# A change to a kernel

A Trainium2 kernel in raw Bass. Each change is traced through the code before it is run; then its result is given, and at the end why.

## The inputs

From the reference program:

~~~python
kernel_name = 'mk_adaln_ffn_d1_seqx_r4_1088e7'
~~~

The reference program's inputs, by name, type and shape:

~~~text
x: float32 [64, 64, 512]
itok_B_0_7: int32 [64]
L0_cond_weights: float32 [8, 64, 64]
L0_ffn_gate_w: float32 [8, 512]
L0_ffn_expert_fc1: float32 [8, 352, 512]
L0_ffn_expert_fc2: float32 [8, 352, 512]
L0_ffn_expert_proj: float32 [8, 512, 352]
L0_ffn_shared_fc1: float32 [1408, 512]
L0_ffn_shared_fc2: float32 [1408, 512]
L0_ffn_shared_proj: float32 [512, 1408]
L0_ffn_shared_gate_w: float32 [1, 512]
~~~

## The kernel

This version passes the check below. Parts that the changes do not touch are left out, as marked.

~~~python
from contextlib import ExitStack
import concourse.bass as bass
from concourse import mybir
ALU = mybir.AluOpType
ACT = mybir.ActivationFunctionType
AX_X = mybir.AxisListType.X
F32 = mybir.dt.float32
F32R = mybir.dt.float32r
BF16 = mybir.dt.bfloat16
I32 = mybir.dt.int32
U32 = mybir.dt.uint32
P = 128
BATCH, CIN, C = 64, 64, 512
DOUT = 64
# ... lines 15 to 23 stand in the diff
FCH = [(0, 128), (128, 128), (256, 96)]
FS = 1408
SCH = FS // P
PARTS = [list(range(0, 5)), list(range(5, 11))]
REGION = [[0, 1, 2, 3, 4], [3, 4, 5, 0, 1, 2]]
EARLY = [2, 3]
BT = 4
BLOCKS = TILES // BT
BN = BT * P
TS = 256
# ... lines 34 to 40 stand in the diff
_at = 0
for _name, _n in (("ident", P), ("before", P), ("rev", E * TILES), ("col", P), ("pidx", 1),
                  ("choice_tile", CHOICES), ("thr", THR), ("xtile", XT)):
    CONST[_name] = (_at, _n)
    _at += _n
NCONST = _at
def build_program(nc, x, subj, cond_w, gates, ew12, ewp, sw12, swp, consts, out):
    xf_dram = nc.dram_tensor("xf_rows", (TOKENS, C), F32, kind="Internal").ap()
    xt_dram = nc.dram_tensor("xf_transposed", (TILES, P, C), F32, kind="Internal").ap()
# ... lines 50 to 54 left out
    with ctx:
        def sb(name, shape, dt):
            return ctx.enter_context(nc.sbuf_tensor(name, shape, dt))
        def sem(name):
            return ctx.enter_context(nc.semaphore(name))
        cst = sb("cst", [P, NCONST], F32)
        gate_w = sb("gate_w", [P, KC, E + 1], F32)
        subj_sb = sb("subj_sb", [1, BATCH], I32)
        before_bf = sb("before_bf", [P, P], BF16)
        ones_bf = sb("ones_bf", [P, P], BF16)
        col_bf = sb("col_bf", [P, P], BF16)
        ctile_bf = sb("ctile_bf", [P, CHOICES], BF16)
# ... lines 67 to 77 left out
        x_hi = sb("x_hi", [P, KC, BN], F32R)
        x_lo = sb("x_lo", [P, KC, BN], F32R)
# ... lines 80 to 91 left out
        xt = sb("xt", [P, 2, KC, P], F32)
        xt_in = sb("xt_in", [P, BT, C], F32)
        free_at = [0]
        def temp(*shape, dt=F32, parts=P):
            n = 1
            for d in shape:
                n *= d
            words = n if dt != BF16 else n // 2
            a = raw12[0:parts, free_at[0]:free_at[0] + words]
            free_at[0] += words
            assert free_at[0] <= 5632
            a = a if dt == F32 else a.bitcast(dt)
            names = "abc"[:len(shape)]
            return a if len(shape) == 1 else a.rearrange(
                f"p ({' '.join(names)}) -> p {' '.join(names)}", **dict(zip(names, shape)))
        top1, top2, tmp, rest, total, scan = (temp(E, TILES) for _ in range(6))
        both_bf = temp(E, TILES, dt=BF16)
        small = temp(8, TILES)
        cmp_thr = temp(E, THR)
        percnt = temp(8, E)
        cmp_tile = temp(XT, E - 1, parts=1)
        te_f = temp(XT, parts=1)
        posf = temp(CHOICES)
        hi_i = temp(CHOICES, dt=I32)
# ... lines 116 to 126 stand in the diff
        ident = const("ident")
# ... lines 128 to 137 stand in the diff
        frow_stored = [sem(f"frow_stored{i}") for i in range(4)]
        ft_done = sem("ft_done")
        fxt_stored = [sem(f"fxt_stored{i}") for i in range(2)]
        fxt_ready = sem("fxt_ready")
        routed = sem("routed")
        logits_kept = sem("logits_kept")
# ... lines 144 to 148 left out
        ranks_done = sem("ranks_done")
        ranks_kept = sem("ranks_kept")
        ids_ready = sem("ids_ready")
        ids_used = sem("ids_used")
        routing_done = sem("routing_done")
        class Ffn:
            def __init__(self, n):
# ... lines 156 to 158 left out
                self.rows_loaded = [sem(f"{n}_rows{i}") for i in range(2)]
                self.t_done = sem(f"{n}_t_done")
                self.x_hi = sem(f"{n}_x_hi")
                self.x_lo = sem(f"{n}_x_lo")
# ... lines 163 to 168 left out
                self.o_kept = sem(f"{n}_o_kept")
        shared = [Ffn("s0"), Ffn("s1")]
# ... lines 171 to 178 left out
        def at_least(eng, s, value):
            if not isinstance(value, int) or value > 0:
                eng.wait_ge(s, value)
        def all_xf_stored(eng):
            for u in range(4):
                eng.wait_ge(frow_stored[u], 16 * (TILES // 4))
# ... lines 185 to 203 left out
        def _(sp):
            def front_load(t, u):
                sp.dma_start(x_tiles[:, u, :], x_rows[bass.ds(t * P, P), :]).then_inc(fx_loaded[u], 16)
            def front_store(t, u):
                sp.wait_ge(frow_ready, t + 1)
                sp.dma_start(xf_dram[bass.ds(t * P, P), :], rows[:, u, :]).then_inc(frow_stored[u], 16)
            def front_store_xt(t, u):
# ... lines 211 to 218 stand in the diff
                front_store(t, k % 4)
            sp.dma_start(subj_sb[:, :], subj).then_inc(maps_in, 16)
# ... lines 221 to 228 stand in the diff
                f, ch = shared[n], PARTS[n][q]
                sp.dma_start(raw12[:, (q % 5) * 1024:(q % 5 + 1) * 1024], sw12[ch]).then_inc(f.raw_loaded[q], 16)
                sp.dma_start(rawp[:, q * 512:(q + 1) * 512], swp[ch]).then_inc(f.raw_loaded[q], 16)
            def load_xt(n, b):
                sp.dma_start(xt_in[:, :, :], xt_dram[bass.ds(b * BT, BT), :, :].rearrange("r p n -> p r n")
                             ).then_inc(shared[n].rows_loaded[0], 16)
# ... lines 235 to 237 left out
            def store_res(n, b):
                sp.wait_ge(row_summed[n], BT * (b + 1))
                sp.dma_start((part_dram, out_rows)[n][bass.ds(b * BN, BN), :].rearrange("(r p) c -> p r c", p=P),
                             res[:, :, :]).then_inc(res_stored[n], 16)
            def shared_step(n, b):
                sp.wait_ge(shared[n].x_lo, b + 1)
                load_xt(n, b + 1)
# ... lines 245 to 255 stand in the diff
                store_res(0, b)
# ... lines 257 to 285 stand in the diff
                sp.dma_start(raw12[:, u * 2816:(u + 1) * 2816], ew12[bass.ds(e, 1), :, :].rearrange("e p n -> (e p) n")
                             ).then_inc(ex.raw_loaded[u], 16)
                w = ewp[bass.ds(e, 1), :, :].rearrange("e f c -> (e f) c")
                sp.dma_start(rawp[:, u * 1536:u * 1536 + 1024].rearrange("p (k c) -> p k c", k=2),
                             w[0:256, :].rearrange("(k p) c -> p k c", p=P)).then_inc(ex.raw_loaded[u], 16)
                sp.dma_start(rawp[0:96, u * 1536 + 1024:(u + 1) * 1536], w[256:F, :]).then_inc(ex.raw_loaded[u], 16)
            sp.wait_ge(routing_done, 1)
# ... lines 293 to 299 stand in the diff
                sp.dma_start(slot_dram[bass.ds(i * TS, TS), :].rearrange("(r p) c -> p r c", p=P),
                             res[:, 2 * u:2 * u + 2, :]).then_inc(y_stored[u], 16)
# ... lines 302 to 305 left out
            with sp.Fori(0, (XT - 3) // 2) as it:
# ... lines 307 to 314 left out
            sp.wait_ge(shared[1].w_lo, 1)
            load_raw(1, 5)
            store_y(XT - 1, 0)
            sp.wait_ge(res_stored[0], 16 * BLOCKS)
# ... lines 319 to 323 left out
            sp.wait_ge(res_stored[1], 16 * BLOCKS)
        @block.gpsimd
        def _(pool):
# ... lines 327 to 343 left out
            def gather_rows(i, u):
# ... lines 345 to 347 left out
                for r in range(2):
                    s = 2 * u + r
                    pool.indirect_dma_start(rows[:, s, :], None, xf_dram,
                                            bass.IndirectOffsetOnAxis(idx_stage[:, s:s + 1].bitcast(U32), 0),
                                            ).then_inc(ex.rows_loaded[u], 16)
# ... lines 353 to 367 left out
            pool.wait_ge(ex.rows_loaded[0], 32 * ((XT + 1) // 2))
# ... lines 369 to 374 left out
        def _(pe):
            def front_map(t, k, bank, loads):
                pe.wait_ge(fx_loaded[k % 4], 16 * loads)
                pe.wait_ge(map_ready, 2 * (t + 1))
                pe.matmul(bank[:, :], wblk[:, k % 4, :], x_tiles[:, k % 4, :], start=True, stop=True).then_inc(cond_done, 1)
# ... lines 380 to 421 stand in the diff
                for k in ks:
                    m = pe.transpose(bank_t[r % 2][:, k * P:(k + 1) * P], source[:, k * P:(k + 1) * P], ident)
                if KC - 1 in ks:
                    m.then_inc(f.t_done, 1)
            def product(dst, stat, moving, first, last, small=None):
                (sh, sl), (mh, ml) = stat, moving
                for i, (a, m) in enumerate(((sh, mh), (sh, ml), (sl, mh))):
                    mm = pe.matmul(dst, a, m, start=(first and i == 0), stop=(last and i == 2))
# ... lines 430 to 447 stand in the diff
                    for h in range(2):
                        for k in range(KC):
                            a = REGION[n][j] * 1024 + k * 256 + h * P
                            m = product(bank_h[2 * (j % 2) + h][:, :], (w12_hi[:, a:a + P], w12_lo[:, a:a + P]),
                                        (x_hi[:, k, :], x_lo[:, k, :]), k == 0, k == KC - 1)
# ... lines 453 to 466 stand in the diff
                    pe.wait_ge(logits_kept, LEAD + SLOTS * b + 3)
                for j in range(chunks):
                    if r == 0:
                        pe.wait_ge(f.h_lo, b * chunks + j + 1)
                        if isinstance(b, int) and b == 0:
                            pe.wait_ge(f.w_lo, 2 * j + 2)
                    c = slice(r * P, (r + 1) * P)
                    w = slice(REGION[n][j] * 512, (REGION[n][j] + 1) * 512)
                    m = product(bank_o[r % 2][:, :], (h_hi[:, j, c], h_lo[:, j, c]),
                                (wp_hi[:, w], wp_lo[:, w]), j == 0, j == chunks - 1)
                    if j == chunks - 1:
                        m.then_inc(f.o_full, 1)
# ... lines 479 to 525 stand in the diff
            for r in range(BT):
                shared_row(0, BLOCKS - 1, r)
            def expert_stage1(i, u):
                pe.wait_ge(ex.x_lo, 2 * (i + 1))
                pe.wait_ge(ex.w_lo, PIECES * i + KC)
                for j, (f0, fn) in enumerate(FCH):
                    at_least(pe, ex.h_mul, 3 * (i - 1) + j + 1)
# ... lines 533 to 538 left out
            def expert_stage2(i, u, following):
                pe.wait_ge(ex.w_lo, PIECES * (i + 1))
                if isinstance(i, int) and i == 0:
                    pe.wait_ge(shared[0].o_kept, TILES)
# ... lines 543 to 558 left out
            def expert_step(i, it, u):
                expert_stage1(i, u)
                pe.wait_ge(ex.rows_loaded[1 - u], 32 * (it + 1 + u))
# ... lines 562 to 569 left out
            pe.wait_ge(ex.o_kept, 2 * XT)
# ... lines 571 to 574 left out
            for r in range(BT):
                shared_row(1, BLOCKS - 1, r)
        @block.scalar
        def _(act):
            copy = lambda o, i: nc.scalar.activation(o, i, ACT.Copy)
            def front_rows(t, k, bank, stores):
                act.wait_ge(cond_done, t + 1)
                if not (isinstance(stores, int) and stores == 0):
# ... lines 583 to 595 stand in the diff
                act.wait_ge(f.t_done, n + r + 1)
                copy(x_hi[:, :, r * P:(r + 1) * P], bank_t[r % 2][:, :].rearrange("p (k t) -> p k t", k=KC)
                     ).then_inc(f.x_hi, 1)
            def split_shared(n, q):
# ... lines 600 to 606 stand in the diff
                        split_shared(n, j + ahead)
# ... lines 608 to 640 stand in the diff
            def split_w(i, u, part):
                pieces = list(expert_pieces(u))
                for k in part:
                    raw, hi, _ = pieces[k]
                    copy(hi, raw).then_inc(ex.w_hi, 1)
            def w_waits(i, u, loads):
                act.wait_ge(ex.raw_loaded[u], 48 * loads)
                at_least(act, ex.o_full, 2 * (i - 1))
            def keep_y(i, u, it):
                for r in range(2):
# ... lines 651 to 653 left out
                    copy(res[:, 2 * u + r, :], bank_o[r][:, :]).then_inc(ex.o_kept, 1)
            def expert_gate(i, j):
                fn = FCH[j][1]
                act.wait_ge(ex.h_full, 3 * i + j + 1)
                nc.scalar.activation(g_sb[0:fn, j * TS:(j + 1) * TS], bank_h[j][0:fn, 0:TS], ACT.Silu).then_inc(ex.g_ready, 1)
# ... lines 659 to 671 left out
            act.wait_ge(shared[0].o_full, TILES)
            split_w(0, 0, range(KC, PIECES))
            act.wait_ge(res_stored[0], 16 * BLOCKS)
# ... lines 675 to 686 left out
            with act.Fori(1, BLOCKS - 1) as b:
                shared_step(1, b)
            gates(1, BLOCKS - 1)
        @block.vector
        def _(dve):
            steps = [0]
            def link(ins):
# ... lines 694 to 704 stand in the diff
                if not (isinstance(stores, int) and stores == 0):
                    dve.wait_ge(fxt_stored[k % 2], 16 * stores)
                nc.vector.tensor_copy(xt[:, k % 2, :, :], bank[:, :].rearrange("p (k t) -> p k t", k=KC)
                                      ).then_inc(fxt_ready, 1)
            def front_logits(t, bank):
# ... lines 710 to 728 stand in the diff
            def over_e(a):
                return a.rearrange("p e t -> p t e")
            def spread(a):
                return a.unsqueeze(1).to_broadcast([P, E, TILES])
            def flat(a):
                return a.rearrange("p e t -> p (e t)")
# ... lines 735 to 740 left out
            def route_first():
# ... lines 742 to 744 left out
            def route_second():
# ... lines 746 to 748 left out
                nc.vector.tensor_tensor(tmp[:, :, :], lg, spread(small[:, 0, :]), ALU.subtract).then_inc(shifted, 1)
            def route_weights():
                dve.wait_ge(exps, 2)
                link(nc.vector.tensor_reduce(small[:, 3, :], over_e(tmp[:, :, :]), AX_X, ALU.add))
                link(nc.vector.reciprocal(p_top[:, 0, :], small[:, 3, :]))
                link(nc.vector.tensor_tensor(p_top[:, 1, :], p_top[:, 0, :], small[:, 2, :], ALU.mult))
                link(nc.vector.memset(tmp[:, :, :], 0.0))
# ... lines 756 to 763 stand in the diff
                ends = scan[:, :, TILES - 1:TILES].rearrange("p e t -> p (e t)")
                link(nc.vector.tensor_copy(prev[:, 1:E], ends[:, 0:E - 1]))
                link(nc.vector.tensor_tensor(cnt, ends, prev, ALU.subtract))
                link(nc.vector.tensor_tensor(cmp_thr[:, :, :], cnt.unsqueeze(2).to_broadcast([P, E, THR]),
                                             const("thr").unsqueeze(1).to_broadcast([P, E, THR]), ALU.is_gt))
                link(nc.vector.tensor_reduce(tiles, cmp_thr[:, :, :], AX_X, ALU.add))
            def tile_experts():
# ... lines 771 to 779 left out
            def choice_slots():
# ... lines 781 to 783 left out
                for k, mask in enumerate((top1, top2)):
                    link(nc.vector.tensor_tensor(tmp[:, :, :], mask[:, :, :], total[:, :, :], ALU.mult))
                    link(nc.vector.tensor_reduce(posf[:, k * TILES:(k + 1) * TILES], over_e(tmp[:, :, :]), AX_X, ALU.add))
            def slot_places():
                slots = slot_of[:, :, :].rearrange("p k t -> p (k t)")
                link(nc.vector.tensor_copy(slots, posf[:, :]))
                nc.vector.tensor_scalar(hi_i[:, :], slots, 7, None, ALU.logical_shift_right)
                link(nc.vector.tensor_scalar(lo_i[:, :], slots, P - 1, None, ALU.bitwise_and))
# ... lines 792 to 811 stand in the diff
                g = slice(tok * width, (tok + 1) * width)
                dve.wait_ge(f.g_ready, n + 1)
                nc.vector.tensor_tensor(h_sb[0:fn, g], bank2, g_sb[0:fn, g], ALU.mult).then_inc(f.h_mul, 1)
# ... lines 815 to 817 left out
                nc.vector.tensor_tensor(h_lo[0:fn, j, 0:width], h_sb[0:fn, g], h_hi[0:fn, j, 0:width], ALU.subtract
                                        ).then_inc(f.h_lo, 1)
            def rest_x(f, n, r):
                dve.wait_ge(f.x_hi, n + 1)
                c = slice(r * P, (r + 1) * P)
                nc.vector.tensor_tensor(x_lo[:, :, c], bank_t[r % 2][:, :].rearrange("p (k t) -> p k t", k=KC),
                                        x_hi[:, :, c], ALU.subtract).then_inc(f.x_lo, 1)
            def split_shared(n, q):
                for k, (raw, hi, lo) in enumerate(shared_pieces(n, q)):
                    dve.wait_ge(shared[n].w_hi, 2 * q + k + 1)
                    nc.vector.tensor_tensor(lo, raw, hi, ALU.subtract).then_inc(shared[n].w_lo, 1)
            def rest_xt(n, b):
                dve.wait_ge(shared[n].x_hi, b + 1)
                nc.vector.tensor_tensor(x_lo[:, :, :].rearrange("p k (r t) -> p r k t", r=BT),
# ... lines 832 to 846 stand in the diff
            def row_sum(n, b, r):
                f, t = shared[n], b * BT + r
                dve.wait_ge(f.o_full, t + 1)
                nc.vector.scalar_tensor_tensor(out=res[:, r, :], in0=bank_o[r % 2][:, :], scalar=s_gate[:, bass.ds(t, 1)],
                                               in1=res[:, r, :], op0=ALU.mult, op1=ALU.add).then_inc(f.o_kept, 1)
                if n == 0:
                    return
                dve.wait_ge(f.o_kept, t + 1)
                dve.wait_ge(picked_in[r % 2], 32 * (b * 2 + r // 2 + 1))
                for k in range(2):
                    last = nc.vector.scalar_tensor_tensor(out=res[:, r, :], in0=picked[:, r % 2, k, :],
                                                          scalar=p_top[:, k, bass.ds(t, 1)],
                                                          in1=res[:, r, :], op0=ALU.mult, op1=ALU.add)
                    if k == 0:
# ... lines 861 to 898 stand in the diff
                for k in part:
                    raw, hi, lo = pieces[k]
                    dve.wait_ge(ex.w_hi, PIECES * i + k + 1)
                    nc.vector.tensor_tensor(lo, raw, hi, ALU.subtract).then_inc(ex.w_lo, 1)
            def expert_hidden(i, j):
                fn = FCH[j][1]
                hidden(ex, 3 * i + j, j, fn, TS, bank_h[j][0:fn, TS:2 * TS], j)
# ... lines 906 to 914 left out
            dve.wait_ge(res_loaded[0], 16 * BLOCKS)
# ... lines 916 to 932 left out
            dve.wait_ge(res_loaded[1], 16 * BLOCKS)
            for r in range(BT):
                row_sum(1, BLOCKS - 1, r)
def constants():
    import numpy as np
    c = {
# ... lines 939 to 941 left out
        "col": np.tile(np.arange(P), (P, 1)),
        "pidx": np.arange(P)[:, None],
        "choice_tile": np.tile(np.arange(CHOICES) % TILES, (P, 1)),
# ... lines 945 to 948 left out
def kernel(x, itok_B_0_7, L0_cond_weights, L0_ffn_gate_w, L0_ffn_expert_fc1, L0_ffn_expert_fc2, L0_ffn_expert_proj,
# ... lines 950 to 954 left out
    gates = np.concatenate([np.asarray(L0_ffn_gate_w), np.asarray(L0_ffn_shared_gate_w)], axis=0)
# ... lines 956 to 978 left out
~~~

## The check

Each version is built for the chip and then run in the instruction-level simulator with its race detector on. The run must end, and the outputs must be finite and agree with the reference within bounds. A version can fail by a data race, a semaphore race, a deadlock, NaN or inf, wrong values, a read of memory that it has not written, or a refusal by the build. The simulator fills memory that was never written with NaN and refuses most reads of bytes that still belong to an earlier tile.

## Change 1, to the kernel above

~~~diff
--- before.py
+++ after.py
@@ -15,9 +15,10 @@
 NSUB = 8
 TOKENS = BATCH * DOUT
 TILES = TOKENS // P
-LEAD = 8
+LEAD = 4
 SLOTS = 8
-FRONT_BLOCKS = (TILES - LEAD) // SLOTS
+FULL = (TILES - LEAD) // SLOTS
+LAST = (TILES - LEAD) % SLOTS
 KC = C // P
 E = 8
 F = 352
@@ -34,7 +35,7 @@
 XT = 2 * TOKENS // TS + E - 1
 HALVES = 2 * XT
 CHOICES = 2 * TILES
-GRP = 16
+GRP = 8
 THR = TOKENS // TS
 BIG = -3.0e38
 CONST = {}
@@ -116,11 +117,11 @@
         lo_i = temp(CHOICES, dt=I32)
         half_bf = temp(CHOICES, dt=BF16)
         lane_bf = temp(CHOICES, dt=BF16)
-        ids_bf = temp(GRP, 2, HALVES, dt=BF16)
+        ids_bf = [temp(GRP, 2, HALVES, dt=BF16) for _ in range(2)]
         tok_f = temp(HALVES)
         pick_bf = picked[:, :, :, :].rearrange("p a b c -> p (a b c)").bitcast(BF16)
-        is_lane = pick_bf[:, 0:GRP * P].rearrange("p (g n) -> p g n", g=GRP)
-        is_half = pick_bf[:, GRP * P:GRP * (P + HALVES)].rearrange("p (g n) -> p g n", g=GRP)
+        is_lane = pick_bf[:, 0:2 * GRP * P].rearrange("p (u g n) -> p u g n", u=2, g=GRP)
+        is_half = pick_bf[:, 2 * GRP * P:GRP * (2 * P + HALVES)].rearrange("p (g n) -> p g n", g=GRP)
         def const(name, parts=P):
             a, n = CONST[name]
             return cst[0:parts, a:a + n]
@@ -128,10 +129,14 @@
         bank_t = [ctx.enter_context(nc.psum_tensor(f"bank_t{i}", [P, 512], F32)) for i in range(2)]
         bank_o = [ctx.enter_context(nc.psum_tensor(f"bank_o{i}", [P, 512], F32)) for i in range(2)]
         bank_h = [ctx.enter_context(nc.psum_tensor(f"bank_h{i}", [P, 512], F32)) for i in range(4)]
+        lead_bank = bank_t + bank_o
         consts_in = sem("consts_in")
+        ident_in = sem("ident_in")
+        gate_w_in = sem("gate_w_in")
         fx_loaded = [sem(f"fx_loaded{i}") for i in range(4)]
         maps_in = sem("maps_in")
         map_zeroed = sem("map_zeroed")
+        lead_hi = sem("lead_hi")
         map_ready = sem("map_ready")
         cond_done = sem("cond_done")
         frow_ready = sem("frow_ready")
@@ -211,8 +216,13 @@
                 sp.wait_ge(fxt_ready, t + 1)
                 sp.dma_start(xt_dram[bass.ds(t, 1), :, :].rearrange("t p n -> (t p) n"),
                              xt[:, u, :, :].rearrange("p k t -> p (k t)")).then_inc(fxt_stored[u], 16)
-            def front_slot(t, k, load):
-                front_store_xt(t - 1, (k - 1) % 2)
+            def lead_store(t):
+                front_store(t, t)
+                sp.wait_ge(fxt_ready, t + 1)
+                sp.dma_start(xt_dram[t], xt_in[:, t, :]).then_inc(fxt_stored[t % 2], 16)
+            def front_slot(t, k, load, follows=True):
+                if follows:
+                    front_store_xt(t - 1, (k - 1) % 2)
                 if load:
                     sp.wait_ge(cond_done, t + 1)
                     front_load(t + 4, k % 4)
@@ -221,8 +231,7 @@
             for k in range(2):
                 sp.dma_start(maps[64 * k:64 * k + 64, :, :], cond_w.rearrange("s c d -> c s d")).then_inc(maps_in, 16)
             front_load(0, 0)
-            sp.dma_start(cst[:, :], consts).then_inc(consts_in, 16)
-            sp.dma_start(gate_w[:, :, :], gates).then_inc(consts_in, 16)
+            sp.dma_start(cst[:, 0:P], consts[:, 0:P]).then_inc(ident_in, 16)
             for t in range(1, 4):
                 front_load(t, t)
             def load_raw(n, q):
@@ -245,11 +254,14 @@
                 store_res(n, b)
                 sp.wait_ge(res_stored[n], 16 * (b + 1))
                 load_res(n, b + 1)
-            def front_step(b, loads):
+            def front_step(b):
+                first = isinstance(b, int) and b == 0
                 for k in range(SLOTS):
-                    front_slot(LEAD + SLOTS * b + k, k, k < loads)
-                    if k == 1:
+                    front_slot(LEAD + SLOTS * b + k, k, True, not first or k > 0)
+                    if k == (4 if first else 1):
                         sp.wait_ge(shared[0].x_lo, b + 1)
+                        if first:
+                            sp.wait_ge(routed, LEAD)
                         for u in range(2):
                             sp.wait_ge(fxt_stored[u], 16 * (2 * b + 4))
                         load_xt(0, b + 1)
@@ -257,29 +269,28 @@
                 sp.wait_ge(res_stored[0], 16 * (b + 1))
                 load_res(0, b + 1)
             load_raw(0, 0)
+            sp.dma_start(gate_w[:, :, :], gates).then_inc(gate_w_in, 16)
             for t in range(4):
-                if t:
-                    front_store_xt(t - 1, (t - 1) % 2)
                 sp.wait_ge(cond_done, t + 1)
                 front_load(t + 4, t)
-                front_store(t, t)
+                if t == 0:
+                    load_raw(0, 1)
+            load_raw(0, 2)
+            for t in range(LEAD):
+                lead_store(t)
+            load_raw(0, 3)
+            load_raw(0, 4)
             load_res(0, 0)
-            for t in range(4, LEAD):
-                front_slot(t, t, True)
-                if t == 4:
-                    for u in range(2):
-                        sp.wait_ge(fxt_stored[u], 32)
-                    load_xt(0, 0)
-                    load_raw(0, 1)
-            for q in range(2, len(PARTS[0])):
-                load_raw(0, q)
-            with sp.Fori(0, FRONT_BLOCKS - 1) as b:
-                front_step(b, SLOTS)
-            front_step(FRONT_BLOCKS - 1, SLOTS - 4)
+            sp.dma_start(cst[:, P:NCONST], consts[:, P:NCONST]).then_inc(consts_in, 16)
+            front_step(0)
+            with sp.Fori(1, FULL) as b:
+                front_step(b)
+            for k in range(LAST):
+                front_slot(LEAD + SLOTS * FULL + k, k, False)
             front_store_xt(TILES - 1, 1)
             for u in range(2):
                 sp.wait_ge(fxt_stored[u], 16 * (TILES // 2))
-            with sp.Fori(FRONT_BLOCKS, FRONT_BLOCKS + 3) as b:
+            with sp.Fori(FULL, BLOCKS - 1) as b:
                 shared_step(0, b)
             def load_expert(i, u):
                 e = sp.value_load(tile_expert[0:1, bass.ds(i, 1)], min_val=0, max_val=E - 1)
@@ -293,7 +304,6 @@
             sp.wait_ge(shared[0].w_lo, 2 * len(PARTS[0]))
             load_expert(0, 0)
             load_expert(1, 1)
-            shared_step(0, BLOCKS - 2)
             store_res(0, BLOCKS - 1)
             def store_y(i, u):
                 sp.wait_ge(ex.o_kept, 2 * (i + 1))
@@ -380,42 +390,41 @@
             def front_transpose(t, k, c, bank):
                 if c == 0:
                     pe.wait_ge(frow_ready, t + 1)
-                    at_least(pe, fxt_ready, t)
+                    if not (isinstance(t, int) and t < LEAD):
+                        pe.wait_ge(fxt_ready, t)
                 m = pe.transpose(bank[:, c * P:(c + 1) * P], rows[:, k % 4, c * P:(c + 1) * P], ident)
                 if c == KC - 1:
                     m.then_inc(ft_done, 1)
-            def front_route(t, k, c, bank):
+            def front_route(t, k, c, bank, source=None):
                 if c == 0:
                     pe.wait_ge(fxt_ready, t + 1)
-                    at_least(pe, logits_kept, t)
-                m = pe.matmul(bank[:, 0:E + 1], xt[:, k % 2, c, :], gate_w[:, c, :], start=(c == 0), stop=(c == KC - 1))
+                    if not (isinstance(t, int) and t < 2):
+                        pe.wait_ge(logits_kept, t)
+                m = pe.matmul(bank[:, 0:E + 1], xt[:, k % 2, c, :] if source is None else source, gate_w[:, c, :], start=(c == 0), stop=(c == KC - 1))
                 if c == KC - 1:
                     m.then_inc(routed, 1)
             for t in range(LEAD):
-                at_least(pe, frow_ready, t - 1)
-                front_map(t, t, bank_h[t % 2], t // 4 + 1)
-                if t == 1:
-                    pe.wait_ge(consts_in, 32)
+                front_map(t, t, bank_h[t], 1)
+            pe.wait_ge(ident_in, 16)
+            for t in range(LEAD):
                 for c in range(KC):
-                    if t >= 1:
-                        front_transpose(t - 1, t - 1, c, bank_t[(t - 1) % 2])
+                    front_transpose(t, t, c, lead_bank[t])
+            pe.wait_ge(gate_w_in, 16)
+            pe.wait_ge(frow_ready, LEAD)
+            for t in range(2):
                 for c in range(KC):
-                    if t >= 2:
-                        front_route(t - 2, t - 2, c, bank_o[t % 2])
-            def front_piece(b, k, c, bank):
+                    front_route(t, t, c, bank_h[2 + t], xt_in[:, t, c * P:(c + 1) * P])
+            def front_piece(b, k, c, bank, slots):
                 t = LEAD + SLOTS * b + k
-                front_transpose(t - 1, k - 1, c, bank_t[1])
-                front_route(t - 2, k - 2, c, bank)
+                lead = isinstance(b, int) and b == 0
+                if k <= slots and not (lead and k == 0):
+                    front_transpose(t - 1, k - 1, c, bank_t[1])
+                if k <= slots + 1:
+                    front_route(t - 2, k - 2, c, bank, xt_in[:, t - 2, c * P:(c + 1) * P] if lead and k < 2 else None)
             def front_slot_map(b, k):
                 t = LEAD + SLOTS * b + k
                 pe.wait_ge(frow_ready, t)
                 front_map(t, k, bank_t[0], 2 * b + (LEAD + k) // 4 + 1)
-            def last_piece(k, c):
-                if k == 0:
-                    front_transpose(TILES - 1, 3, c, bank_t[1])
-                    front_route(TILES - 2, 0, c, bank_o[1])
-                else:
-                    front_route(TILES - 1, 1, c, bank_o[1])
             def transpose_rows(f, n, r, source, ks=range(KC)):
                 if 0 in ks:
                     at_least(pe, f.x_lo, n + r - 1)
@@ -430,18 +439,16 @@
                     if small:
                         small(i)
                 return mm
-            def shared_stage1(n, b, between=None, front=False, last_front=False):
+            def shared_stage1(n, b, between=None, front=0):
                 f, chunks = shared[n], len(PARTS[n])
                 pe.wait_ge(f.x_lo, b + 1)
                 for j in range(chunks):
                     if isinstance(b, int) and b == 0:
                         pe.wait_ge(f.w_lo, 2 * j + 1)
-                    if front or last_front:
+                    if front:
                         if j == 0:
                             at_least(pe, f.o_kept, BT * b)
-                            if isinstance(b, int) and b == 0:
-                                pe.wait_ge(frow_ready, LEAD)
-                        if j == 1 and not (isinstance(b, int) and b == 0):
+                        if j == 1:
                             pe.wait_ge(logits_kept, LEAD + SLOTS * b - 2)
                     last = max(q for q in range(-2, j) if q % chunks % 2 == j % 2)
                     at_least(pe, f.h_mul, b * chunks + last + 1)
@@ -453,14 +460,12 @@
                             if h == 1 and k == KC - 1:
                                 m.then_inc(f.h_full, 1)
                             if h == 1 and front:
-                                front_piece(b, j, k, bank_o[1])
-                            if h == 1 and last_front and j < 2:
-                                last_piece(j, k)
-                    if front:
+                                front_piece(b, j, k, bank_o[1], front)
+                    if j < front:
                         front_slot_map(b, j)
                     if between:
                         between(j)
-            def shared_row(n, b, r, front=False):
+            def shared_row(n, b, r, front=0):
                 f, chunks = shared[n], len(PARTS[n])
                 at_least(pe, f.o_kept, b * BT + r - 1)
                 if front and r == 1:
@@ -479,47 +484,42 @@
                     if front and r < 3 and j >= 1:
                         if r == 0 and j == 1:
                             pe.wait_ge(f.h_mul, b * chunks + chunks - 1)
-                        front_piece(b, chunks + r, j - 1, bank_h[3])
-                if front and r < 3:
+                        front_piece(b, chunks + r, j - 1, bank_h[3], front)
+                if r < 3 and chunks + r < front:
                     front_slot_map(b, chunks + r)
-            def shared_step(n, b, between=None, front=False, last_front=False):
-                shared_stage1(n, b, between, front, last_front)
+            def shared_step(n, b, between=None, after_row=None, front=0):
+                shared_stage1(n, b, between, front)
                 for r in range(BT):
                     shared_row(n, b, r, front)
-            def rank_products(j):
-                if j != 0:
-                    return
+                    if after_row:
+                        after_row(r)
+            def rank_products():
                 both = both_bf[:, :, :].rearrange("p e t -> p (e t)")
                 pe.wait_ge(both_ready, 1)
-                pe.wait_ge(shared[0].o_kept, (FRONT_BLOCKS + 1) * BT)
-                pe.matmul(bank_o[0][:, 0:E * TILES], before_bf[:, :], both, start=True, stop=True)
-                pe.matmul(bank_o[1][:, 0:E * TILES], ones_bf[:, :], both, start=True, stop=True).then_inc(ranks_done, 1)
+                pe.matmul(bank_t[0][:, 0:E * TILES], before_bf[:, :], both, start=True, stop=True)
+                pe.matmul(bank_t[1][:, 0:E * TILES], ones_bf[:, :], both, start=True, stop=True).then_inc(ranks_done, 1)
             def slot_table(g):
-                if g >= CHOICES // GRP:
-                    return
+                pe.wait_ge(ids_ready, g + 1)
                 if g == 0:
-                    pe.wait_ge(shared[0].o_kept, (FRONT_BLOCKS + 2) * BT)
-                pe.wait_ge(ids_ready, g + 1)
+                    pe.wait_ge(ranks_kept, 1)
                 for j in range(GRP):
-                    m = pe.matmul(bank_o[0][:, 0:2 * HALVES], is_lane[:, j, :],
-                                  ids_bf[:, j, :, :].rearrange("p a b -> p (a b)"),
+                    m = pe.matmul(bank_t[0][:, 0:2 * HALVES], is_lane[:, g % 2, j, :],
+                                  ids_bf[g % 2][:, j, :, :].rearrange("p a b -> p (a b)"),
                                   start=(g == 0 and j == 0), stop=(g == CHOICES // GRP - 1 and j == GRP - 1))
                 m.then_inc(ids_used, 1)
-            shared_step(0, 0, front=True)
-            with pe.Fori(1, FRONT_BLOCKS) as b:
-                shared_step(0, b, front=True)
-            shared_step(0, FRONT_BLOCKS, last_front=True)
-            shared_stage1(0, FRONT_BLOCKS + 1, rank_products)
-            pe.wait_ge(ranks_kept, 1)
-            for r in range(BT):
-                shared_row(0, FRONT_BLOCKS + 1, r)
-            shared_stage1(0, FRONT_BLOCKS + 2, slot_table)
+            def at(steps):
+                return lambda j: [step() for step in steps.get(j, [])]
+            def table(g):
+                return [lambda: slot_table(g)]
+            shared_step(0, 0, front=SLOTS)
+            with pe.Fori(1, FULL) as b:
+                shared_step(0, b, front=SLOTS)
+            shared_step(0, FULL, front=LAST)
+            shared_step(0, FULL + 1, at({3: [rank_products]}))
+            shared_step(0, FULL + 2, None, at({0: table(0)}))
+            shared_step(0, FULL + 3, at({0: table(1), 2: table(2), 3: table(3), 4: table(4)}), at({0: table(5)}))
+            shared_stage1(0, BLOCKS - 1, at({1: table(6), 2: table(7)}))
             pe.wait_ge(routing_done, 1)
-            for r in range(BT):
-                shared_row(0, FRONT_BLOCKS + 2, r)
-            for b in range(FRONT_BLOCKS + 3, BLOCKS - 1):
-                shared_step(0, b)
-            shared_stage1(0, BLOCKS - 1)
             pe.wait_ge(ex.rows_loaded[0], 32)
             for r in range(2):
                 transpose_rows(ex, 0, r, rows[:, r, :])
@@ -583,13 +583,11 @@
                     act.wait_ge(frow_stored[k % 4], 16 * stores)
                     act.wait_ge(ft_done, t - 3)
                 copy(rows[:, k % 4, :], bank[:, :]).then_inc(frow_ready, 1)
-            for t in range(LEAD):
-                front_rows(t, t, bank_h[t % 2], t // 4)
             def front_slot(b, k):
                 front_rows(LEAD + SLOTS * b + k, k, bank_t[0], 2 * b + (LEAD + k) // 4)
             def split_xt(n, b):
                 f = shared[n]
-                act.wait_ge(f.rows_loaded[0], 16 * (b + 1))
+                act.wait_ge(f.rows_loaded[0], 16 * (b + n))
                 copy(x_hi[:, :, :].rearrange("p k (r t) -> p r k t", r=BT),
                      xt_in[:, :, :].rearrange("p r (k t) -> p r k t", k=KC)).then_inc(f.x_hi, 1)
             def split_x(f, n, r):
@@ -600,7 +598,7 @@
                 act.wait_ge(shared[n].raw_loaded[q], 32)
                 for raw, hi, _ in shared_pieces(n, q):
                     copy(hi, raw).then_inc(shared[n].w_hi, 1)
-            def gates(n, b, ahead=0, front=False):
+            def gates(n, b, ahead=0, front=0):
                 f, chunks = shared[n], len(PARTS[n])
                 for j in range(chunks):
                     if ahead and j + ahead < chunks:
@@ -608,33 +606,41 @@
                     act.wait_ge(f.h_full, b * chunks + j + 1)
                     nc.scalar.activation(g_sb[:, (j % 2) * BN:(j % 2 + 1) * BN], bank_h[2 * (j % 2)][:, :], ACT.Silu
                                          ).then_inc(f.g_ready, 1)
-                    if front:
+                    if j < front:
                         front_slot(b, j)
             def block_gate(b):
                 act.wait_ge(logits_kept, BT * (b + 1))
                 nc.scalar.activation(s_gate[:, bass.ds(b * BT, BT)],
                                      logits[:, E, bass.ds(b * BT, BT)], ACT.Sigmoid).then_inc(gate_ready, 1)
-            def shared_step(n, b, ahead=0, front=False):
+            def shared_step(n, b, ahead=0, front=0):
                 gates(n, b, ahead, front)
                 if n == 0:
                     block_gate(b)
+                late = SLOTS - 1 if front == SLOTS else len(PARTS[0])
+                for k in range(len(PARTS[0]), late):
+                    front_slot(b, k)
                 split_xt(n, b + 1)
-                if front:
-                    for k in range(len(PARTS[0]), SLOTS):
-                        front_slot(b, k)
+                for k in range(late, front):
+                    front_slot(b, k)
             def routing_exps():
                 act.wait_ge(shifted, 1)
                 nc.scalar.activation(tmp[:, :, :], tmp[:, :, :], ACT.Exp).then_inc(exps, 1)
                 nc.scalar.activation(small[:, 2, :], small[:, 2, :], ACT.Exp).then_inc(exps, 1)
+            for t in range(LEAD):
+                front_rows(t, t, bank_h[t], 0)
             split_shared(0, 0)
-            split_xt(0, 0)
+            for t in range(LEAD):
+                act.wait_ge(ft_done, t + 1)
+                hi = copy(x_hi[:, :, t * P:(t + 1) * P], lead_bank[t][:, :].rearrange("p (k t) -> p k t", k=KC))
+                hi.then_inc(lead_hi, 1)
             split_shared(0, 1)
-            shared_step(0, 0, EARLY[0], True)
-            with act.Fori(1, FRONT_BLOCKS) as b:
-                shared_step(0, b, front=True)
-            shared_step(0, FRONT_BLOCKS)
+            shared_step(0, 0, EARLY[0], SLOTS)
+            with act.Fori(1, FULL) as b:
+                shared_step(0, b, front=SLOTS)
+            shared_step(0, FULL, front=LAST)
+            shared_step(0, FULL + 1)
             routing_exps()
-            with act.Fori(FRONT_BLOCKS + 1, BLOCKS - 1) as b:
+            with act.Fori(FULL + 2, BLOCKS - 1) as b:
                 shared_step(0, b)
             gates(0, BLOCKS - 1)
             block_gate(BLOCKS - 1)
@@ -694,11 +700,6 @@
                 steps[0] += 1
                 ins.then_inc(dve_step, 1)
                 dve.wait_ge(dve_step, steps[0])
-            dve.wait_ge(consts_in, 32)
-            nc.vector.memset(ones_bf[:, :], 1.0)
-            nc.vector.tensor_copy(before_bf[:, :], const("before"))
-            nc.vector.tensor_copy(col_bf[:, :], const("col"))
-            link(nc.vector.tensor_copy(ctile_bf[:, :], const("choice_tile")))
             def front_xt(t, k, bank, stores):
                 dve.wait_ge(ft_done, t + 1)
                 at_least(dve, routed, t - 1)
@@ -710,19 +711,12 @@
                 dve.wait_ge(routed, t + 1)
                 nc.vector.tensor_copy(logits[:, :, bass.ds(t, 1)].rearrange("p e t -> p (e t)"), bank[:, 0:E + 1]
                                       ).then_inc(logits_kept, 1)
-            for t in range(1, LEAD):
-                front_xt(t - 1, t - 1, bank_t[(t - 1) % 2], (t - 1) // 2)
-                if t >= 2:
-                    front_logits(t - 2, bank_o[t % 2])
-            def front_slot(b, k):
+            def front_slot(b, k, slots):
                 t = LEAD + SLOTS * b + k
-                front_xt(t - 1, k - 1, bank_t[1], 4 * b + (LEAD + k - 1) // 2)
-                front_logits(t - 2, bank_o[1] if k < len(PARTS[0]) else bank_h[3])
-            def front_last(j):
-                if j == 0:
-                    front_xt(TILES - 1, 3, bank_t[1], (TILES - 1) // 2)
-                if j < 2:
-                    front_logits(TILES - 2 + j, bank_o[1])
+                if k <= slots and not (isinstance(b, int) and b == 0 and k == 0):
+                    front_xt(t - 1, k - 1, bank_t[1], 4 * b + (LEAD + k - 1) // 2)
+                if k <= slots + 1:
+                    front_logits(t - 2, bank_o[1] if k < len(PARTS[0]) else bank_h[3])
             lg = logits[:, 0:E, :]
             rev = const("rev").rearrange("p (e t) -> p e t", e=E)
             prev, cnt, tiles, upto, first, off, zero = (percnt[:, k, :] for k in range(7))
@@ -756,8 +750,8 @@
                 link(nc.vector.memset(percnt[:, :, :], 0.0))
             def expert_starts():
                 dve.wait_ge(ranks_done, 1)
-                nc.vector.tensor_copy(flat(rest), bank_o[0][:, 0:E * TILES])
-                nc.vector.tensor_copy(flat(total), bank_o[1][:, 0:E * TILES]).then_inc(ranks_kept, 1)
+                nc.vector.tensor_copy(flat(rest), bank_t[0][:, 0:E * TILES])
+                nc.vector.tensor_copy(flat(total), bank_t[1][:, 0:E * TILES]).then_inc(ranks_kept, 1)
                 dve.wait_ge(ranks_kept, 1)
                 link(nc.vector.tensor_tensor_scan(out=flat(scan), data0=flat(total), data1=flat(tmp), initial=0.0,
                                                   op0=ALU.add, op1=ALU.add))
@@ -792,20 +786,20 @@
                 nc.vector.tensor_copy(half_bf[:, :], hi_i[:, :])
                 link(nc.vector.tensor_copy(lane_bf[:, :], lo_i[:, :]))
             def choice_ids(g):
-                at_least(dve, ids_used, g)
+                at_least(dve, ids_used, g - 1)
                 c = slice(g * GRP, (g + 1) * GRP)
-                nc.vector.tensor_tensor(is_lane, col_bf[:, :].unsqueeze(1).to_broadcast([P, GRP, P]),
+                nc.vector.tensor_tensor(is_lane[:, g % 2, :, :], col_bf[:, :].unsqueeze(1).to_broadcast([P, GRP, P]),
                                         lane_bf[:, c].unsqueeze(2).to_broadcast([P, GRP, P]), ALU.is_equal)
                 link(nc.vector.tensor_tensor(is_half, col_bf[:, 0:HALVES].unsqueeze(1).to_broadcast([P, GRP, HALVES]),
                                              half_bf[:, c].unsqueeze(2).to_broadcast([P, GRP, HALVES]), ALU.is_equal))
-                nc.vector.tensor_scalar(ids_bf[:, :, 0, :], is_half, const("pidx"), None, ALU.mult)
-                nc.vector.tensor_tensor(ids_bf[:, :, 1, :], is_half,
+                nc.vector.tensor_scalar(ids_bf[g % 2][:, :, 0, :], is_half, const("pidx"), None, ALU.mult)
+                nc.vector.tensor_tensor(ids_bf[g % 2][:, :, 1, :], is_half,
                                         ctile_bf[:, c].unsqueeze(2).to_broadcast([P, GRP, HALVES]), ALU.mult
                                         ).then_inc(ids_ready, 1)
             def slot_tokens():
                 dve.wait_ge(ids_used, CHOICES // GRP)
-                link(nc.vector.tensor_copy(tok_f[:, :], bank_o[0][:, 0:HALVES]))
-                link(nc.vector.scalar_tensor_tensor(out=tok_f[:, :], in0=bank_o[0][:, HALVES:2 * HALVES], scalar=float(P),
+                link(nc.vector.tensor_copy(tok_f[:, :], bank_t[0][:, 0:HALVES]))
+                link(nc.vector.scalar_tensor_tensor(out=tok_f[:, :], in0=bank_t[0][:, HALVES:2 * HALVES], scalar=float(P),
                                                     in1=tok_f[:, :], op0=ALU.mult, op1=ALU.add))
                 nc.vector.tensor_copy(token_of[:, :], tok_f[:, :]).then_inc(routing_done, 1)
             def hidden(f, n, j, fn, width, bank2, tok):
@@ -832,15 +826,13 @@
                                         xt_in[:, :, :].rearrange("p r (k t) -> p r k t", k=KC),
                                         x_hi[:, :, :].rearrange("p k (r t) -> p r k t", r=BT), ALU.subtract
                                         ).then_inc(shared[n].x_lo, 1)
-            def hiddens(n, b, ahead=0, between=None, front=False, last_front=False):
+            def hiddens(n, b, ahead=0, between=None, front=0):
                 f, chunks = shared[n], len(PARTS[n])
                 for j in range(chunks):
                     if ahead and j + ahead < chunks:
                         split_shared(n, j + ahead)
                     if front:
-                        front_slot(b, j)
-                    if last_front:
-                        front_last(j)
+                        front_slot(b, j, front)
                     hidden(f, b * chunks + j, j, P, BN, bank_h[2 * (j % 2) + 1][:, :], j % 2)
                     if between:
                         between(j)
@@ -861,38 +853,54 @@
                         last.then_inc(pick_half, 1)
                         dve.wait_ge(pick_half, t + 1)
                 last.then_inc(picked_used, 1)
-            def shared_tail(n, b, front=False):
+            def shared_tail(n, b, front=0):
                 if n == 0:
                     dve.wait_ge(gate_ready, b + 1)
                 dve.wait_ge(res_loaded[n], 16 * (b + 1))
                 for r in range(BT):
                     if front and r < 3:
-                        front_slot(b, len(PARTS[0]) + r)
+                        front_slot(b, len(PARTS[0]) + r, front)
                     row_sum(n, b, r)
-                    if r == 0:
+                    if r == (2 if front == SLOTS else 0):
                         rest_xt(n, b + 1)
             def steps_of(at):
                 return lambda j: at[j]() if j in at else None
+            for t in range(LEAD):
+                dve.wait_ge(ft_done, t + 1)
+                nc.vector.tensor_copy(xt_in[:, t, :], lead_bank[t][:, :]).then_inc(fxt_ready, 1)
             split_shared(0, 0)
-            rest_xt(0, 0)
+            for t in range(LEAD):
+                dve.wait_ge(lead_hi, t + 1)
+                c = slice(t * P, (t + 1) * P)
+                lo = nc.vector.tensor_tensor(x_lo[:, :, c], lead_bank[t][:, :].rearrange("p (k t) -> p k t", k=KC),
+                                             x_hi[:, :, c], ALU.subtract)
+            lo.then_inc(shared[0].x_lo, 1)
+            for t in range(2):
+                front_logits(t, bank_h[2 + t])
             split_shared(0, 1)
-            hiddens(0, 0, EARLY[0], front=True)
-            shared_tail(0, 0, front=True)
-            with dve.Fori(1, FRONT_BLOCKS) as b:
-                hiddens(0, b, front=True)
-                shared_tail(0, b, front=True)
-            hiddens(0, FRONT_BLOCKS, between=steps_of({2: route_first, 3: route_second}), last_front=True)
-            shared_tail(0, FRONT_BLOCKS)
+            hiddens(0, 0, EARLY[0], front=SLOTS)
+            shared_tail(0, 0, front=SLOTS)
+            with dve.Fori(1, FULL) as b:
+                hiddens(0, b, front=SLOTS)
+                shared_tail(0, b, front=SLOTS)
+            hiddens(0, FULL, front=LAST)
+            shared_tail(0, FULL, front=LAST)
+            dve.wait_ge(consts_in, 16)
+            nc.vector.memset(ones_bf[:, :], 1.0)
+            nc.vector.tensor_copy(before_bf[:, :], const("before"))
+            nc.vector.tensor_copy(col_bf[:, :], const("col"))
+            link(nc.vector.tensor_copy(ctile_bf[:, :], const("choice_tile")))
+            hiddens(0, FULL + 1, between=steps_of({0: route_first, 1: route_second}))
+            shared_tail(0, FULL + 1)
             route_weights()
-            hiddens(0, FRONT_BLOCKS + 1, between=steps_of({1: expert_starts, 2: tile_experts, 3: choice_slots, 4: slot_places}))
-            shared_tail(0, FRONT_BLOCKS + 1)
-            choice_ids(0)
-            hiddens(0, FRONT_BLOCKS + 2, between=lambda j: choice_ids(j + 1) if j + 1 < CHOICES // GRP else slot_tokens() if j == 4 else None)
-            shared_tail(0, FRONT_BLOCKS + 2)
-            for b in range(FRONT_BLOCKS + 3, BLOCKS - 1):
-                hiddens(0, b)
-                shared_tail(0, b)
-            hiddens(0, BLOCKS - 1)
+            expert_starts()
+            hiddens(0, FULL + 2, between=steps_of({0: tile_experts, 1: choice_slots, 2: slot_places, 3: lambda: choice_ids(0)}))
+            shared_tail(0, FULL + 2)
+            choice_ids(1)
+            hiddens(0, FULL + 3, between=lambda j: choice_ids(j + 2) if j < 4 else None)
+            shared_tail(0, FULL + 3)
+            choice_ids(6)
+            hiddens(0, BLOCKS - 1, between=steps_of({0: lambda: choice_ids(7), 2: slot_tokens}))
             dve.wait_ge(gate_ready, BLOCKS)
             def split_w(i, u, part):
                 pieces = list(expert_pieces(u))
~~~

### Trace

1. The hunks in order.
   - Constants: `LEAD` 8→4, `FULL`/`LAST` replace `FRONT_BLOCKS`, `GRP` 16→8.
   - Routing temporaries: `ids_bf` becomes two tiles, and `is_lane` gains two halves inside `picked`.
   - Names: `lead_bank = bank_t + bank_o`, and semaphores `ident_in`, `gate_w_in`, `lead_hi`.
   - SP: `lead_store`, constants loaded in two parts, `front_step` with a special first block, new raw load order, loops bounded by `FULL`.
   - PE: a lead of four maps, four transposes and two routes. `front_piece` takes `slots`. Rank and table products move to `bank_t`.
   - ACT: `split_xt` waits on `16 * (b + n)`. The lead fills `x_hi` from `lead_bank`. Slots are reordered.
   - DVE: the lead fills `xt_in` and `x_lo`. Constants are converted later. Routing steps are respread.

2. Sizes. TOKENS = 4096, TILES = 32, BLOCKS = 8, FULL = 28 // 8 = 3, LAST = 4, XT = 39, HALVES = 78, CHOICES = 64. `ids_bf` took 16·2·78/2 = 1248 words and now takes 2·(8·2·78/2) = 1248, so `raw12` use does not grow. In `picked`, 16·(128+78) = 3296 bf16 values become 8·(256+78) = 2672. Both fit.

3. Lead on SP and PE. `front_map(t, t, bank_h[t], 1)` uses four fresh banks and loads 0..3, one per `fx_loaded`. `ident_in` reaches 16 before the transposes, and `gate_w_in` before the routes. Does route 0 overwrite `bank_h[2]` while ACT still reads it? `pe.wait_ge(frow_ready, LEAD)` comes after all four ACT copies, so that closes. The source `xt_in[:, t, ...]` is written by DVE with `.then_inc(fxt_ready, 1)`, and the route waits on `fxt_ready` t+1.

4. `xt_in` reuse. The first `load_xt(0, 1)` stands at k == 4, after `routed` ≥ 4 and `fxt_stored[u]` ≥ 64. By then tiles 0..7 have been stored, four per parity, so 64 is exact. Its readers are the routes and the lead stores, and both are covered. For b = 1 the wait is 96 with tile 12's store issued as a seventh on parity 0. DVE's `front_xt(12)` already waited for 96 before SP could issue that store, so no mixed count arises.

5. First front slots. Tile 4: `front_map(4, 0, bank_t[0], 2)` needs `fx_loaded[0]` ≥ 32, and `front_load(4, 0)` supplies it. `front_rows(4, ...)` waits `frow_stored[0]` ≥ 16 and `ft_done` ≥ 1. `front_xt(4, 0, bank_t[1], 2)` needs `fxt_stored[0]` = 32, from lead tiles 0 and 2. PE's route 2 needs `logits_kept` ≥ 2, which the two lead `front_logits` give. At j == 1 the wait is 4 + 0 − 2 = 2, met the same way. These counts agree.

6. `lead_bank` readers. DVE copies `lead_bank[t]` to `xt_in` after `ft_done`, and ACT copies the same bank to `x_hi` after the same `ft_done`. Does anything order these two reads? No printed wait does. The Trainium skill's PSUM page counts two engines reading one bank and quadrant at once as a collision. ACT first runs `split_shared(0, 0)`, which waits for raw weights, so overlap depends on timing. Both accesses are reads, so no stored data conflicts. This stays a possibility and not a certainty.

7. Block 0's `x_lo`. DVE waits `lead_hi` t+1, subtracts four times, and the last increments `shared[0].x_lo` to 1. PE's `shared_stage1(0, 0)` waits `x_lo` ≥ 1, which also frees all the lead banks. Block 0 starts.

8. The counters for block 1. The removed pair `split_xt(0, 0)` and `rest_xt(0, 0)` used to raise `shared[0].x_hi` and `x_lo` to 1 each. The new lead raises `x_lo` to 1, while its `x_hi` copies carry only `hi.then_inc(lead_hi, 1)`. Does anything else raise `shared[0].x_hi`? On the printed lines it is raised by `split_xt` (once per call) and by `split_x`, whose printed waits follow row transposes and which the shared lead does not call. So after the lead, `shared[0].x_hi` = 0.

9. End of block 0. ACT's `shared_step(0, 0, EARLY[0], SLOTS)` runs `gates`, `block_gate`, slots 5 and 6, then `split_xt(0, 1)`. The `rows_loaded[0]` wait is 16·(1+0) = 16, met by `load_xt(0, 1)`. The copy raises `x_hi` from 0 to 1.

10. DVE's `shared_tail(0, 0, front=SLOTS)` calls `rest_xt(0, 1)` at r == 2. Its line is unchanged: `dve.wait_ge(shared[n].x_hi, b + 1)`, so it wants 2. Was this line shifted by n as `split_xt` was? The hunk at 832 begins below it and does not alter it. The value available is 1.

11. Where could the second increment come from? `split_xt(0, 2)` is in ACT's `shared_step(0, 1)`, behind `gates(0, 1)`, whose first wait is `h_full` ≥ 1·5 + 0 + 1 = 6. That needs PE's `shared_stage1(0, 1)`, which waits `x_lo` ≥ 2. The increment to 2 is issued by `rest_xt(0, 1)`, the instruction that is waiting. DVE waits on ACT, ACT on PE, PE on DVE. SP's later loads cannot break the cycle.

12. Remaining places, briefly. Table products: `choice_ids(g)` waits `ids_used` ≥ g − 1 for its half of `is_lane` and `ids_bf`, which matches two buffers. `is_half` is used by DVE alone. `rank_products` writes `bank_t`, whose last front readers finished in block FULL. `n == 1` keeps `16 * (b + 1)` in `split_xt` and `b + 1` in `rest_xt`, which agree for that pass.

13. Weighing. The unordered bank reads in step 6 depend on timing and are reads only. The cycle of steps 8 to 11 follows on every schedule: `shared[0].x_hi` stands at 1 while DVE wants 2 in block 0's tail. The forecast is a hang before block 1's first product.

Verdict before the run: it deadlocks (chance of passing: 4 in 100).

### Result

The version failed with a data race.

~~~text
PsumBankConflict: PSUM bank conflict (core 0): Activation READ(bank_t0) and the earlier DVE READ(bank_t0) both use PSUM bank 0, partitions 0-31, and nothing orders them: the earlier instruction is DVE instruction #1 and engine Activation is only synchronized with DVE instructions through #0.
Prior Instruction I-4995 : DVE TensorCopy wait:S[ft_done]>=1 out=[dt.float32@xt_in_set:[[2048, 128], [1, 512]]] in=[dt.float32@bank_t0_set:[[512, 128], [1, 512]]]  update:S[fxt_ready]++1
Current Instruction I-4434 : ACT Activation wait:S[ft_done]>=1 out=[dt.float32r@x_hi_set:[[2048, 128], [512, 4], [1, 128]]] in=[dt.float32@bank_t0_set:[[512, 128], [1, 512]], 0, 1, 0] func=ActivationFunctionType.Copy  update:S[lead_hi]++1
~~~

## Trying a fix

Step 6 found the PSUM fault: DVE's I-4995 and Activation's I-4434 both wait only `ft_done` >= 1 before reading `bank_t0`. ACT must wait for DVE's `fxt_ready`. Steps 8 to 11 found a second fault, hidden here: `rest_xt` needs `b + n`.

~~~diff
--- before.py
+++ after.py
@@ -631,5 +631,5 @@
             split_shared(0, 0)
             for t in range(LEAD):
-                act.wait_ge(ft_done, t + 1)
+                act.wait_ge(fxt_ready, t + 1)
                 hi = copy(x_hi[:, :, t * P:(t + 1) * P], lead_bank[t][:, :].rearrange("p (k t) -> p k t", k=KC))
                 hi.then_inc(lead_hi, 1)
@@ -822,5 +822,5 @@
                     nc.vector.tensor_tensor(lo, raw, hi, ALU.subtract).then_inc(shared[n].w_lo, 1)
             def rest_xt(n, b):
-                dve.wait_ge(shared[n].x_hi, b + 1)
+                dve.wait_ge(shared[n].x_hi, b + n)
                 nc.vector.tensor_tensor(x_lo[:, :, :].rearrange("p k (r t) -> p r k t", r=BT),
                                         xt_in[:, :, :].rearrange("p r (k t) -> p r k t", k=KC),
~~~

Each lead copy on ACT now follows DVE's read of that bank, and DVE's subtraction already waits `lead_hi`. DVE's copies need only PE, so no cycle arises. In `rest_xt`, block 1 now wants the single count that `split_xt(0, 1)` gives, and pass 1 keeps its counts. The remaining risk is a fault in the respread routing, such as `is_half` reused on DVE, or a count on a left-out line. A pass is likelier than not. Chance of passing: 83 in 100.

The patched version passed the check.

The run confirms both edits together; neither was tested alone, and the patched version was not run on a chip. The patch cures, giving up any overlap of the two reads of one bank. "ACT must wait" is too strong: DVE's copy waiting on `lead_hi` would also order them. "DVE's copies need only PE" is false: the transposes wait on `frow_ready`, raised by ACT's earlier copies, still without a cycle.

## Why change 1 failed

The deciding rule is in the Trainium skill's PSUM page: two engines on one bank and quadrant at once collide, reads against reads included. A shared producer does not order its two consumers.

Before the change ACT did not read the lead's transpose banks: `split_xt(0, 0)` took its input from `xt_in` in SBUF, and DVE alone emptied the banks.

The results on a chip could be wrong: the page measures `PSUM_COLLISION` and wrong data for ScalarE-read with VectorE-read when the streams overlap. Whether they overlap here was not run; ACT's preceding `split_shared(0, 0)` waits for weights.

The second rule, read from the code: when a change removes an increment, every later wait that counted it has to drop by the amount of that increment (one, for `x_hi`), unless another increment takes its place. `split_xt(0, 0)` was removed and the new lead copies do not raise `x_hi`, so the patch lowers the waits of pass 0 in `rest_xt` to `b`.

The trace in hindsight. Step 6 found the exact pair and then went wrong. It wrote "Both accesses are reads, so no stored data conflicts. This stays a possibility and not a certainty." The PSUM page it cited says colliding reads mostly return wrong data. The detector asks whether a wait orders the two accesses, and step 6 itself said "No printed wait does". That made the report certain on the printed code.

Step 13 then ranked by certainty on the chip's timing and not by which is met first. The pair lies in the lead, before the block 0 tail where the cycle closes.

The second fault, of steps 8 to 11, holds on the printed lines; it rests on no left-out line raising `shared[0].x_hi` before that wait. The failing run stopped before it could show, and the patched version mends it in the same patch, so no run shows the hang itself.

To carry over. When a change makes two engines use the same PSUM bank and quadrant after one shared semaphore, look for a wait, or a chain of waits, that orders the two accesses; where there is none, the pair is a bank conflict even if both only read, and it ranks before any later hang.
